# Transformer macaron block: half-step mixture-of-experts FFN, attention, second FFN

A Trainium2 kernel in Tile, and a series of changes to it. Each change is traced through the code, then its result is given.

The kernel keeps x in SBUF as 32 blocks of 128 rows and runs a top-2-of-8 expert FFN with a shared expert, then attention in units of a batch and a group, then a second FFN. A Python clock, Sched, models the engines and decides while tracing when each background generator continues and which engine pick returns; the main thread emits the FFN jobs through Pipe.step and the attention steps. Matmuls use fp16 or float32r high and low parts, or plain float32, and accumulate in PSUM tiles of the tags A, B, AV and M. Expert rows are scattered to DRAM, read back transposed, and their results gathered by combine into x. Python flags such as ready, done, written and mset fix the order of tracing, and semaphores and tile slots follow from that order.

## The inputs

The reference program's inputs, by name, type and shape:

~~~text
L0_attn_x: float32 [8, 512, 128]
L0_attn_Wq: float32 [128, 128]
L0_attn_bq: float32 [128]
L0_attn_Wk: float32 [128, 128]
L0_attn_bk: float32 [128]
L0_attn_Wv: float32 [128, 128]
L0_attn_bv: float32 [128]
L0_attn_Wo: float32 [128, 128]
L0_attn_bo: float32 [128]
L0_ffn_Wg: float32 [128, 8]
L0_ffn_W1: float32 [8, 128, 512]
L0_ffn_b1: float32 [8, 512]
L0_ffn_W2: float32 [8, 512, 128]
L0_ffn_b2: float32 [8, 128]
L0_ffn_Ws1: float32 [128, 512]
L0_ffn_bs1: float32 [512]
L0_ffn_Ws2: float32 [512, 128]
L0_ffn_bs2: float32 [128]
~~~

## The kernel

This version passes the check below. Parts that the changes do not touch are left out, as marked.

~~~python
from contextlib import ExitStack
import concourse.bass as bass
import concourse.tile as tile
from concourse import bass_isa, mybir
from concourse.masks import make_identity
from concourse._compat import with_exitstack
F32 = mybir.dt.float32
F32R = mybir.dt.float32r
F16 = mybir.dt.float16
I32 = mybir.dt.int32
AF = mybir.ActivationFunctionType
ALU = mybir.AluOpType
AX = mybir.AxisListType
PSUM = bass.MemoryType.PSUM
DRAM = bass.MemoryType.DRAM
BUFS = {"A": 2, "B": 2, "AV": 1, "M": 1}
TS = 256
PKF = 1158
XN = 2
XS = 4.0
def rdma(eng, out, in_):
    eng.dma_start(out=out.bitcast(F32), in_=in_.bitcast(F32))
class Until:
    def __init__(self, t):
        self.t = t
def nelem(shape):
    n = 1
    for k in shape:
        n *= k
    return n
# ... lines 31 to 43 left out
class Sched:
    def __init__(self):
        self.c = {"PE": 0.0, "V": 0.0, "S": 0.0, "G": 0.0, "P": 0.0, "D": 0.0}
        self.w, self.r, self.use, self.base, self.ring = {}, {}, {}, {}, {}
        self.bg = []
        self.m = self.busy = False
        self.fin = 0.0
    @property
    def now(self):
        return self.c["PE"]
    def tile(self, t, tag, bufs):
        q = self.ring.setdefault(tag, [])
        n = t.tensor.name
        if len(q) >= bufs:
            self.base[n] = self.use.get(q[-bufs], 0.0)
        q.append(n)
        return t
    def ready(self, ap):
        return max([self.w.get(k, 0.0) for k in region(ap)] + [self.base.get(ap.tensor.name, 0.0)])
    def deps(self, outs, ins, pe=False):
        t = 0.0
        for i in ins:
            for k in region(i):
                t = max(t, self.w.get(k, 0.0))
        for o in outs:
            for k in region(o):
                t = max(t, 0.0 if pe else self.w.get(k, 0.0), self.r.get(k, 0.0), self.base.get(k[0], 0.0))
        return t
    def op(self, key, cost, outs, ins, dma=0):
        c = self.c
        t = max(c[key], self.deps(outs, ins, key == "PE"))
        ro = [k for o in outs for k in region(o)]
        ri = [k for i in ins for k in region(i)]
        c[key] = t + cost
        if dma:
            c["D"] = max(c["D"], min(t, self.now) + 1.0) + dma / 360e3
            e = max(c["D"], t + cost + 0.5 + dma / 360e3) + 1.0
        else:
            e = t + cost + 0.1
        for k in ri:
            self.r[k] = max(self.r.get(k, 0.0), e)
            self.use[k[0]] = max(self.use.get(k[0], 0.0), e)
        for k in ro:
            self.w[k] = e
            self.use[k[0]] = max(self.use.get(k[0], 0.0), e)
        self.fin = max(self.fin, e)
    def spawn(self, gen, gate="VS", prio=3, lim=1.0):
        self.bg.append([self.now, gen, gate, 0.0, lim, prio])
        self.bg.sort(key=lambda e: e[5])
        return gen
    def alive(self, gens):
        return any(t[1] is g for t in self.bg for g in gens)
    LIM = {"V": 1.0, "S": 1.0, "G": 4.0}
    def pump(self):
# ... lines 98 to 101 left out
        c = self.c
        while again:
            again = False
            t = self.now
            for k in "VSGP":
                c[k] = max(c[k], t)
            for e in list(self.bg):
                if e[0] > t or any(c[k] > t + self.LIM[k] * e[4] for k in e[2]):
                    continue
                self.resume(e, t)
                again = True
                break
        self.busy = False
    def fill(self, key, t):
        if self.busy:
            return
# ... lines 118 to 128 left out
    def resume(self, e, t):
        self.fin = 0.0
        d = next(e[1], "end")
        e[3] = max(e[3], self.fin)
        if d == "end":
            self.bg.remove(e)
        elif isinstance(d, Until):
            e[0] = d.t
        elif d:
            e[0] = max(t, e[3]) if self.fin else max(e[3], t + d)
        else:
            e[0] = t
    def idle(self, cond):
        n = 0
        while not cond():
            self.c["PE"] += 0.1
            self.pump()
            n += 1
            assert n < 3000, [(e[1].__name__, round(e[0],1), e[2]) for e in self.bg]
def free(ap):
    return nelem(ap.shape[1:])
class Eng:
    def __init__(self, sched, eng, key):
        self.s, self.e, self.k = sched, eng, key
    def cost(self, name, a, k):
        if "dma" in name:
            return 1.05 if self.k == "G" else 1.24 if k.get("transpose") else 0.48
        if name == "value_load":
            return 0.6
        if name == "partition_all_reduce":
            return 1.0
        o = a[0] if a else k["out"]
        n = free(o)
        if self.k == "PE":
            r = a[2] if name == "matmul" else a[1]
            n = free(r) if name == "matmul" else 128
            d = r.dtype
            if d == F32:
                return max(4 * n, 512) / 2400 / (4 if "tile_position" in k else 1)
            return max(n, 96) / 2400
        if self.k == "V":
            return 0.07 + (6.3 * n if name == "reciprocal" else 1.04 * (free(a[1]) if name in ("tensor_reduce", "bn_stats") else n)) / 1000
        if self.k == "S":
            return 0.24 + 0.5 * n / 1000
        if self.k == "G":
            return 0.1 + 2.3 * n / 1000
        return 0.6
    def __getattr__(self, name):
        f = getattr(self.e, name)
        def call(*a, **k):
            aps = [v for v in a if isinstance(v, bass.AP)]
            kv = {n: (v.ap if isinstance(v, bass.IndirectOffsetOnAxis) else v) for n, v in k.items()}
            kin = [v for n, v in kv.items() if n != "out" and isinstance(v, bass.AP)]
            if name == "value_load":
                outs, ins = [], aps + kin
            elif "accum_out" in k:
                outs, ins = aps[:1] + [k["accum_out"]], aps[1:]
            elif "out" in k:
                outs, ins = [k["out"]], aps + kin
            else:
                outs, ins = aps[:1], aps[1:] + kin
            dma = 0
            if "dma" in name:
                o = min((k["out"], k["in_"]), key=lambda v: nelem(v.shape))
                dma = nelem(o.shape) * mybir.dt.size(o.dtype) * (1.23 if k.get("transpose") else 1.0)
                if k.get("out_offset") is not None:
                    free_w, outs = outs, []
            if self.k in "VS" and not self.s.busy:
                self.s.fill(self.k, self.s.deps(outs, ins))
            self.s.op(self.k, self.cost(name, a, k), outs, ins, dma)
            if name == "indirect_dma_start" and not outs:
                for q in region(free_w[0]):
                    self.s.w[q] = self.s.fin
            r = f(*a, **k)
            if self.k == "PE":
                self.s.pump()
            return r
        return call
@with_exitstack
def macaron_kernel(ctx: ExitStack, tc: tile.TileContext, a, out: bass.AP):
    nc = tc.nc
    sc_ = Sched()
    V, S, G, PE, SP = (Eng(sc_, e, k) for e, k in ((nc.vector, "V"), (nc.scalar, "S"), (nc.gpsimd, "G"), (nc.tensor, "PE"), (nc.sync, "P")))
    spawn, pump, idle = sc_.spawn, sc_.pump, sc_.idle
    IO = bass.IndirectOffsetOnAxis
    cs = ctx.enter_context(tc.tile_pool(name="cst", bufs=1))
    sb = ctx.enter_context(tc.tile_pool(name="sb", bufs=1))
    ps = ctx.enter_context(tc.tile_pool(name="ps", bufs=1, space=PSUM))
    dr = ctx.enter_context(tc.tile_pool(name="drm", bufs=1, space=DRAM))
    def T(shape, name, dt=F32, bufs=1):
        return sc_.tile(sb.tile(shape, dt, name=name, bufs=bufs), name, bufs)
    def P_(shape, name):
        return sc_.tile(ps.tile(shape, F32, name=name, bufs=BUFS[name]), name + "psum", BUFS[name])
    def lockm():
        while sc_.m:
            yield 0.2
        sc_.m = True
    def freem():
        sc_.m = False
    lk = {}
    def take(name, n):
        while lk.get(name, 0) >= n:
            yield 0.2
        lk[name] = lk.get(name, 0) + 1
    def give(name):
        lk[name] -= 1
    def pick(*opts):
        return min(opts, key=lambda o: sc_.c[o[0].k] + o[1])[0]
    x = cs.tile([128, 32, 128], F32, name="x")
    def load_x(g):
        SP.dma_start(out=x[:, 4 * g : 4 * g + 4, :], in_=a["x"][512 * g : 512 * g + 512, :].rearrange("(t p) d -> p t d", p=128))
        xl.add(g)
# ... lines 241 to 243 left out
    ident = cs.tile([128, 128], F32, name="ident")
    make_identity(nc, ident)
    id16 = cs.tile([128, 128], F16, name="id16")
    G.tensor_copy(id16, ident)
    ones = cs.tile([128, 128], F16, name="ones")
    U = cs.tile([128, 128], F16, name="U")
    T8 = cs.tile([128, 2, 160], F16, name="T8")
    E8 = cs.tile([128, 8], F16, name="E8")
    u8 = cs.tile([128, 8, 8], F32, name="u8")
    bs2h = cs.tile([128, 128], F32, name="bs2h")
    ct = {}
    tmp = ExitStack()
    tp = tmp.enter_context(tc.tile_pool(name="tmp", bufs=1))
    def consts():
        G.memset(ones, 1.0)
        G.affine_select(U, ones, [[1, 128]], ALU.is_gt, 0.0, base=0, channel_multiplier=-1)
        ti = tp.tile([128, 2, 160], I32, name="ti")
# ... lines 261 to 265 left out
        ):
            i = tp.tile([128, *w], I32, name=n + "_i")
            G.iota(i, pat, base=base, channel_multiplier=cm)
            f = cs.tile([128, *w], dt, name=n)
# ... lines 270 to 273 left out
        gt = tp.tile([128, 2, 160], F32, name="gt")
# ... lines 275 to 278 left out
        eq = tp.tile([128, 2, 160], F32, name="eq")
# ... lines 280 to 286 left out
    pk = dr.tile([8, 128, PKF], F32, name="pk")
    junk = tp.tile([128, 512], mybir.dt.bfloat16, name="junk")
    spk = cs.tile([128, PKF], F32, name="spk")
    wgh = cs.tile([128, 2, 8], F16, name="wgh")
    wgu = cs.tile([128, 1], F32, name="wgu")
    def prep_loads(which):
        n = 8 if which == "e" else 1
        w1 = tp.tile([128, n, 512], F32, name="w1" + which)
        w2 = tp.tile([128, n, 512], F32, name="w2" + which)
        b1 = tp.tile([128, n, 4], F32, name="b1" + which)
        wg = tp.tile([128, 8], F32, name="wg") if n == 1 else None
        if n == 1:
            S.dma_start(out=w1[:, 0, :], in_=a["ws1"])
            S.dma_start(out=wg, in_=a["wg"])
            S.dma_start(out=b1[:, 0, :], in_=a["bs1"].rearrange("(c p) -> p c", p=128))
            S.dma_start(out=w2[:, 0].rearrange("p (c d) -> p c d", d=128), in_=a["ws2"].rearrange("(c p) d -> p c d", p=128))
            S.dma_start(out=bs2h, in_=a["bs2"].partition_broadcast(128))
        else:
            S.dma_start(out=b1, in_=a["b1"].rearrange("e (c p) -> p e c", p=128))
        return n, w1, w2, b1, wg
    def paced():
        n, w1, w2, b1, wg = le
        def room():
            while sc_.c["D"] > sc_.now + 2.0:
                yield 0.3
# ... lines 312 to 329 left out
    def prep(which, loaded):
        n, w1, w2, b1, wg = loaded
        k = 4 if n == 1 else 3
        mx = tp.tile([128, k, n], F32, name="mx" + which)
# ... lines 334 to 346 left out
        am = tp.tile([128, k, n], F32, name="am" + which)
# ... lines 348 to 357 left out
        m2 = tp.tile([128, nm, n], F32, name="m2" + which)
# ... lines 359 to 367 left out
        ex = tp.tile([128, nm, n], I32, name="ex" + which)
        V.tensor_scalar(ex, m2.bitcast(I32), 0x7F800000, None, ALU.bitwise_and)
        yield 0.2
        sg = tp.tile([128, nm, n], F32, name="sg" + which)
# ... lines 372 to 374 left out
        s1x = tp.tile([128, n], F32, name="s1x" + which)
        V.tensor_scalar(s1x, sg[:, 0, :], XS, None, ALU.mult)
        if n == 1:
            wt = tp.tile([128, 8], F32, name="wgt")
# ... lines 379 to 385 left out
        un = tp.tile([128, n], F32, name="un" + which)
# ... lines 387 to 391 left out
        b1s = tp.tile([128, n, 4], F32, name="b1s" + which)
# ... lines 393 to 415 left out
    def prep_one(e, w1, w2, b1s, sg, un):
        yield from take("pkt", 3)
        t = sc_.tile(tp.tile([128, PKF], F32, name="pkt", bufs=3), "pkt", 3)
        SP.dma_start(out=t[:, 1028:1156], in_=a["b2"][e].partition_broadcast(128))
        for i, wx in ((0, w1), (1, w2)):
            yield from split(t, wx, e, i, sg[:, i, e : e + 1])
        S.copy(t[:, 1024:1028], b1s[:, e, :])
        S.copy(t[:, 1156:1158], un[:, e : e + 1].broadcast_to([128, 2]))
        yield 0.5
        SP.dma_start(out=pk[e], in_=t)
        yield 2.0
        give("pkt")
    MAGIC = float(0x5F3759DF + 0x40000000 - 0x400000)
    def ln_stats(t0, n, res, mul=None, bufs=4):
        bufs = 1 if n > 8 else bufs
        mv = T([128, n, 2], f"ln_mv{n}", bufs=bufs)
        st = T([128, n, 6], f"ln_st{n}", bufs=bufs)
        for i in range(n):
            while (t0 + i) // 4 not in xl:
                yield 0.3
            yield Until(sc_.ready(x[:, t0 + i, :]))
            V.bn_stats(st[:, i, :], x[:, t0 + i, :])
            yield
        for i in range(n):
            V.bn_aggr(mv[:, i, :], st[:, i, :])
            yield
        hv = T([128, n], f"ln_v{n}", bufs=bufs)
        yield 0.2
        V.tensor_scalar(hv, mv[:, :, 1], 1e-5, -0.5, ALU.add, ALU.mult)
        yield 0.2
        y = T([128, n], f"ln_y{n}", bufs=bufs)
        yi = y.bitcast(I32)
        V.tensor_scalar(yi, hv.bitcast(I32), 1, None, ALU.logical_shift_right)
        yield 0.2
        V.tensor_scalar(yi, yi, -1.0, MAGIC, ALU.mult, ALU.add)
        q = T([128, n], f"ln_q{n}", bufs=bufs)
        for k in range(3):
            yield 0.2
            V.tensor_tensor(q, y, y, ALU.mult)
            yield 0.2
            V.tensor_tensor(q, q, hv, ALU.mult)
            yield 0.2
            V.scalar_tensor_tensor(y, q, 1.5, y, ALU.add, ALU.mult)
        if mul:
            yield 0.2
            V.tensor_scalar(y, y, mul, None, ALU.mult)
        res += [mv, y]
        yield 0.2
    def ln_apply(xn, t0, n, mv, y, o=0):
        for i in range(n):
            e = pick((V, 0.2), (G, 0.7))
            e.tensor_scalar(xn[:, i, :], x[:, t0 + i, :], mv[:, o + i, 0:1], y[:, o + i : o + i + 1], ALU.subtract, ALU.mult)
            yield
        yield 0.5
    xra = cs.tile([128, 32, 2, 128], F16, name="xra")
    def addb(g):
        yield 0.1
        xv = x[:, 4 * g : 4 * g + 4, :]
        G.tensor_tensor(xv, xv, bs2h.unsqueeze(1).broadcast_to([128, 4, 128]), ALU.add)
    def stage1(f, g, ln=None):
        if ln is None:
            ln = []
            yield from ln_stats(4 * g, 4, ln, XS)
            ln.append(0)
        mv, y, o = ln
        yield from take("xn", XN)
        xn = T([128, 4, 128], "xn", bufs=XN)
        yield from ln_apply(xn, 4 * g, 4, mv, y, o)
        xr = xra[:, 4 * g : 4 * g + 4]
        S.copy(xr[:, :, 0, :], xn)
        yield 0.9
        e = pick((V, 0.6), (G, 1.3))
        e.tensor_tensor(xr[:, :, 1, :], xn, xr[:, :, 0, :], ALU.subtract)
        give("xn")
        yield 0.5
        if f["xT"] is None:
            SP.dma_start(out=f["xnd"][512 * g : 512 * g + 512, :].rearrange("(t p) d -> p t d", p=128), in_=xr.rearrange("p t h d -> p t (h d)"))
        if f["xT"] is not None:
            yield from lockm()
            pt = P_([128, 512], "M").bitcast(F16).rearrange("p (h t d) -> p h t d", h=2, d=128)
            for t in range(4):
                for h in range(2):
                    PE.transpose(pt[:, h, t, :], xr[:, t, h, :], id16)
            yield 0.3
            xT = sc_.tile(tp.tile([128, 2, 512], F16, name="xTg", bufs=8), "xTg1", 8)
            o = xT.rearrange("p h (t d) -> p h t d", d=128)
            if pick((V, 1.1), (S, 0.8)) is V:
                V.tensor_copy(o, pt)
            else:
                S.copy(o, pt)
            freem()
            f["xT"][g] = xT
        else:
            yield 2.0
            yield from take("xTg", 1)
            xi = T([128, 1024], "xTg", F16, bufs=1)
            SP.dma_start(out=xi, in_=f["xnd"][512 * g : 512 * g + 512, :].rearrange("s (h d) -> (s h) d", d=128), transpose=True)
            xT = xi.rearrange("p (s h) -> p h s", h=2)
        yield 1.0
        yield from lockm()
        pl = P_([128, 4, 8], "M")
        for t in range(4):
            for i, (h, wh) in enumerate(((0, 0), (1, 0), (0, 1))):
                PE.matmul(pl[:, t, :], xT[:, h, bass.ts(t, 128)], wgh[:, wh, :], start=(i == 0), stop=(i == 2))
        yield 0.4
        if f["xT"] is None:
            give("xTg")
        if pick((V, 0.1), (S, 0.3)) is V:
            V.tensor_copy(f["L"][:, 4 * g : 4 * g + 4, :], pl)
        else:
            S.copy(f["L"][:, 4 * g : 4 * g + 4, :], pl)
        freem()
        f["ready"].add(g)
        spawn(addb(g), "G", 6)
    def HT():
        return T([128, 512], "h", bufs=13)
    class Pipe:
        AHEAD = 2
        LAG = 2
        def __init__(self):
            self.jobs = []
            self.n = self.ld = self.wd = 0
            self.d = {}
            self.late = []
            self.pend = []
        def chunk(self, i):
            f, r, k = self.jobs[i]
            if r is None and f["xT"] is not None:
                c = 256 * (k % 2)
                self.d[i] = {"x": f["xT"][k // 2][:, :, c : c + 256]}
                self.ld = i + 1
                return
            m = 1
            while m < 4 and i + m < len(self.jobs) and self.jobs[i + m][1] is r and self.jobs[i + m][2] == k + m:
                m += 1
            if k == 0:
                m = 1
            xx = T([128, 2048], "xx", F16, bufs=3)
            src = f["xnd"] if r is None else r["xs"]
            ins = SP.dma_start(out=xx[:, 0 : 512 * m], in_=src[256 * k : 256 * (k + m), :].rearrange("s (h d) -> (s h) d", d=128), transpose=True).ins
            if r is not None and k == 0:
                for q in r["scat"]:
                    tc.add_manual_dep(ins, q.name, mybir.DependencyInfo(mybir.DependencyClass.Sync, mybir.DependencyReason.DATA), reason="rows scattered")
            for q in range(m):
                self.d[i + q] = {"x": xx[:, 512 * q : 512 * q + 512].rearrange("p (s h) -> p h s", h=2)}
            self.ld = i + m
        def load(self, i):
            f, r, k = self.jobs[i]
            if r is None:
                self.d[i]["wt"] = spk
                return
            er = SP.value_load(r["eid"][0:1, k : k + 1], min_val=0, max_val=7)
            wt = T([128, PKF], "wt", bufs=5)
            SP.dma_start(out=wt, in_=pk[bass.ds(er, 1)].rearrange("o p c -> (o p) c"))
            self.d[i]["wt"] = wt
        def mm1(self, i, fp):
            if i >= len(self.jobs):
                return
            d = self.d[i]
            if fp == 0:
                d["hh"] = HT().bitcast(F16).rearrange("p (c t) -> p c t", t=256)
                d["hl"] = HT().bitcast(F16).rearrange("p (c t) -> p c t", t=256)
            xx, wt, hh, hl = d["x"], d["wt"], d["hh"], d["hl"]
            p = P_([128, 2, 256], "A")
            h32 = HT().rearrange("p (c t) -> p c t", t=256)
            wh = wt.bitcast(F16)
            fcs = (2 * fp, 2 * fp + 1)
            for fc in fcs:
                o = fc * 128
                for n, (off, xp) in enumerate(((0, 0), (0, 1), (512, 0))):
                    PE.matmul(p[:, fc - 2 * fp, :], wh[:, off + o : off + o + 128], xx[:, xp, :], start=(n == 0), stop=(n == 2))
            for fc in fcs:
                S.activation(h32[:, fc - 2 * fp, :], p[:, fc - 2 * fp, :], AF.Relu, bias=wt[:, 1024 + fc : 1025 + fc])
            fs = slice(2 * fp, 2 * fp + 2)
            if pick((V, 0.6), (S, 0.52)) is V:
                V.tensor_copy(hh[:, fs, :], h32)
            else:
                S.copy(hh[:, fs, :], h32)
            pick((V, 0.6), (G, 1.5)).tensor_tensor(hl[:, fs, :], h32, hh[:, fs, :], ALU.subtract)
        def mm2(self, i, t):
            if i not in self.d:
                return
            d = self.d[i]
            if t == 0:
                d["y"] = P_([128, 2, 128], "B")
            hh, hl, wt, y = d["hh"], d["hl"], d["wt"], d["y"]
            wh = wt.bitcast(F16)
            f, r, k = self.jobs[i]
            n = 0
            for fc in range(4):
                for hx, off in ((hh, 1024), (hh, 1536), (hl, 1024)):
                    PE.matmul(y[:, t, :], hx[:, fc, bass.ts(t, 128)], wh[:, off + fc * 128 : off + fc * 128 + 128], start=(n == 0), stop=(n == 11))
                    n += 1
            if t == 0:
                return
            del self.d[i]
            if r is None:
                xv = x[:, 2 * k : 2 * k + 2, :]
                V.scalar_tensor_tensor(xv, y, spk[:, 1156:1157], xv, ALU.mult, ALU.add)
                f["added"].add(k)
            else:
                ys = T([128, 2, 128], "ys", bufs=4)
                V.scalar_tensor_tensor(ys, y, wt[:, 1156:1157], wt[:, 1028:1156].unsqueeze(1).broadcast_to([128, 2, 128]), ALU.mult, ALU.add)
                self.late.append((r, k, ys))
        def flush(self, keep):
            while self.late and (len(self.late) > keep or sc_.ready(self.late[0][2]) <= sc_.now):
                r, k, ys = self.late.pop(0)
                SP.dma_start(out=r["yd"][TS * k : TS * k + TS, :].rearrange("(k p) d -> p k d", p=128), in_=ys)
                if k == r["ntile"] - 1:
                    r["written"] = True
        def feed(self, i):
            n = min(len(self.jobs), i + self.AHEAD + 1)
            while self.wd < n:
                if self.ld <= self.wd:
                    self.chunk(self.wd)
                self.load(self.wd)
                self.wd += 1
                self.flush(1)
        def step(self):
            i = self.n
            if i >= len(self.jobs) and not self.d:
                self.flush(0)
                return False
            self.flush(2)
            if i < len(self.jobs):
                self.feed(i)
                self.mm1(i, 0)
                self.mm1(i, 1)
                self.pend.append(i)
                self.n += 1
            if self.pend and (len(self.pend) > self.LAG or i >= len(self.jobs)):
                q = self.pend.pop(0)
                self.mm2(q, 0)
                self.mm2(q, 1)
            return True
    def route(f, t0, nt, r, tg, xs):
        ntile = (nt * 128 * 2) // TS + 7
        r.update(t0=t0, nt=nt, ntile=ntile)
        r["yd"] = dr.tile([ntile * TS, 128], F32, name="yd" + tg)
        L = f["L"][:, t0 : t0 + nt, :]
# ... lines 656 to 660 left out
        D = 0.25
# ... lines 662 to 682 left out
        M = T(sh, "M", F16)
# ... lines 684 to 686 left out
        W = nt * 8
# ... lines 688 to 768 left out
    def scatter(r):
        for k in range(r["nt"]):
            for s in range(2):
                G.memset(dum, 0.0)
                i = G.indirect_dma_start(
                    out=r["xs"][:], out_offset=IO(ap=r["pi"][:, s, k : k + 1], axis=0),
                    in_=xra[:, r["t0"] + k].rearrange("p h d -> p (h d)"), in_offset=None,
                ).ins
                if r["scat"]:
                    tc.declare_no_dep(i, group=r["tg"], reason="each row is another slot's")
                tc.add_to_no_dep_group(r["tg"], i)
                r["scat"].append(i)
                yield
        r["done"] = True
    def combine(r, t):
        yg = []
        k = t - r["t0"]
        for s in range(2):
            y = T([128, 128], "yg", bufs=10)
            G.indirect_dma_start(out=y[:], out_offset=None, in_=r["yd"][:], in_offset=IO(ap=r["pi"][:, s, k : k + 1], axis=0))
            yg.append(y)
            yield
        yield 4.0
        for s in range(2):
            V.scalar_tensor_tensor(x[:, t, :], yg[s], r["w"][s][:, k : k + 1], x[:, t, :], ALU.mult, ALU.add)
            yield 0.2
    def combines(r, ts, f=None, cap=4):
        while not r.get("written") or "w" not in r:
            yield 0.5
        yield Until(sc_.ready(r["yd"][:]))
        q = []
        for t in ts:
            c = combine(r, t)
            spawn(c, "GV")
            q.append(c)
            while len(q) >= cap:
                yield 0.3
                q = [c for c in q if sc_.alive([c])]
        while q:
            yield 0.3
            q = [c for c in q if sc_.alive([c])]
    def new_ffn(n):
        return {"xnd": dr.tile([4096, 256], F16, name=f"xnd{n}"), "L": T([128, 32, 8], "L"), "ready": set(), "added": set(), "xT": {} if n == 1 else None}
    f1 = new_ffn(1)
    ls = prep_loads("s")
    NA = 12
    r1a, r1b, r2a, r2b = {}, {}, {}, {}
    xsA = dr.tile([(NA + 7) * TS, 256], F16, name="xsA")
    xsB = dr.tile([(32 - NA + 7) * TS, 256], F16, name="xsB")
    dum = cs.tile([1, 1], F32, name="dum")
    zt = tp.tile([128, 512], F16, name="zt")
    V.memset(zt, 0.0)
    def zeros(xs, q=None):
        v = xs.rearrange("(p r) d -> p (r d)", p=128).rearrange("p (n c) -> p n c", c=512)
        n = v.shape[1]
        i, j = (0, n) if q is None else (q * n // 4, (q + 1) * n // 4)
        SP.dma_start(out=v[:, i:j, :], in_=zt.unsqueeze(1).broadcast_to([128, j - i, 512]))
    le = prep_loads("e")
    def lns(t0, n):
        res = []
        yield from ln_stats(t0, n, res, XS)
        for g in range(t0 // 4, (t0 + n) // 4):
            spawn(stage1(f1, g, res + [4 * g - t0]), prio=2 if t0 < NA else 4, lim=1.0 if t0 < NA else 0.7)
    def routes():
        while not {0, 1, 2} <= f1["ready"] or "done" not in ct:
            yield 0.2
        yield from route(f1, 0, NA, r1a, "1a", xsA)
        while len(f1["ready"]) < 8:
            yield 0.2
        yield from route(f1, NA, 32 - NA, r1b, "1b", xsB)
    def halve():
        yield 8.0
        G.tensor_scalar(bs2h, bs2h, 0.5, None, ALU.mult)
    spawn(routes(), prio=1)
    spawn(lns(0, 8), prio=2)
    ps_ = spawn(prep("s", ls), prio=2)
    spawn(halve())
    spawn(consts())
    spawn(paced(), "", prio=2)
    spawn(lns(8, 4), prio=2)
    spawn(lns(12, 20), prio=4, lim=0.7)
    pe_ = spawn(prep("e", le), prio=3, lim=0.7)
    p = Pipe()
    idle(lambda: not sc_.alive([ps_]))
    shared = list(range(16))
    def more(f, rs):
        for r in list(rs):
            if "done" in r:
                rs.remove(r)
                p.jobs += [(f, r, i) for i in range(r["ntile"])]
                return True
            break
        if shared and shared[0] // 2 in f["ready"]:
            p.jobs.append((f, None, shared.pop(0)))
            return True
        return False
    def run(f, rs, left=0, extra=None):
        while rs or shared or len(p.jobs) - p.n > left:
            while len(p.jobs) - p.n <= p.AHEAD + 2 and more(f, rs):
                pass
            if p.n < len(p.jobs):
                p.step()
            else:
                n = len(p.jobs)
                idle(lambda: more(f, rs))
    todo = [r1a]
    while todo or sc_.alive([pe_]) or shared:
        while len(p.jobs) - p.n <= p.AHEAD + 2 and more(f1, [] if sc_.alive([pe_]) else todo):
            pass
        if p.n < len(p.jobs):
            p.step()
        else:
            idle(lambda: more(f1, [] if sc_.alive([pe_]) else todo))
    tmp.close()
    at = ctx.enter_context(tc.tile_pool(name="att", bufs=1))
    def TA(shape, name, dt=F32, bufs=1):
        return sc_.tile(at.tile(shape, dt, name=name, bufs=bufs), name, bufs)
    w = {}
    for n in ("wq", "wk", "wv", "wo"):
        w[n] = cs.tile([128, 128], F32, name=n)
        SP.dma_start(out=w[n], in_=a[n])
    for n in ("bq", "bk"):
        w[n] = cs.tile([128, 1], F32, name=n)
        SP.dma_start(out=w[n], in_=a[n].rearrange("(p o) -> p o", o=1))
    bvc = cs.tile([128, 1], F32, name="bvc")
    bo4 = cs.tile([128, 128], F32, name="bo4")
    SP.dma_start(out=bvc, in_=a["bv"].rearrange("(p o) -> p o", o=1))
    SP.dma_start(out=bo4, in_=a["bo"].partition_broadcast(128))
    scale = float(1.0 / (8 ** 0.5))
    onr = at.tile([2, 512], F32R, name="onr")
    NKZ = 3
    kz = [at.tile([128, 4, 512], F32R, name=f"kz{i}") for i in range(NKZ)]
    vz = [at.tile([128, 33, 32], F32, name=f"vz{i}") for i in range(3)]
    qd = [dr.tile([512, 512], F32R, name=f"qd{b}") for b in range(8)]
    kd = [dr.tile([384, 512], F32R, name=f"kd{b}") for b in range(8)]
    sd = [dr.tile([16, 512], F32, name=f"sd{b}") for b in range(8)]
    rd = [dr.tile([16, 512], F32, name=f"rd{b}") for b in range(8)]
    def att_init():
# ... lines 907 to 910 left out
        yield 3.0
        S.copy(onr, o)
        for i in range(NKZ):
            for j in range(4):
                S.copy(kz[i][:, j, :], z)
                yield Until(sc_.now + 1.0)
        for b in range(8):
# ... lines 918 to 933 left out
        freem()
    def qkv(b):
        ln = []
        yield from ln_stats(4 * b, 4, ln)
        yield from take("xn", XN)
        xn = T([128, 4, 128], "xn", bufs=XN)
        yield from ln_apply(xn, 4 * b, 4, *ln)
        while sc_.alive([ai]):
            yield 0.3
        xv = x[:, 4 * b : 4 * b + 4, :]
        G.tensor_tensor(xv, xv, bo4.unsqueeze(1).broadcast_to([128, 4, 128]), ALU.add)
        yield from lockm()
        pt = P_([128, 512], "M")
        for t in range(4):
            PE.transpose(pt[:, bass.ts(t, 128)], xn[:, t, :], ident)
        give("xn")
        yield 0.3
        xt = T([128, 512], "xt", bufs=1)
        S.copy(xt, pt)
        freem()
        yield 0.8
        for nm, dd in (("q", qd[b]), ("k", kd[b])):
            yield from lockm()
            p = P_([128, 512], "M")
            PE.matmul(p, w["w" + nm], xt, start=True, stop=True)
            yield 0.3
            f = TA([128, 512], "qf", bufs=1)
            S.activation(f, p, AF.Identity, bias=w["b" + nm])
            hi = TA([128, 512], "qhi", F32R, bufs=2)
            S.activation(hi, p, AF.Identity, bias=w["b" + nm])
            freem()
            lo = TA([128, 512], "qlo", F32R, bufs=2)
            yield 1.3
            G.tensor_tensor(lo, f, hi.bitcast(F32), ALU.subtract)
            his, los = ((0, 1), 2) if nm == "q" else ((0, 2), 1)
            for s in his:
                rdma(SP, dd[128 * s : 128 * s + 128, :], hi)
            yield 2.0
            rdma(SP, dd[128 * los : 128 * los + 128, :], lo)
        while vfree[0] < b - 3:
            yield 0.3
        yield from lockm()
        p = P_([128, 512], "M")
        for t in range(4):
            PE.matmul(p[:, bass.ts(t, 128)], xt[:, bass.ts(t, 128)], w["wv"], start=True, stop=True)
        yield 0.4
        vo = vz[b % 3][:, 0:32].rearrange("p (c h) (d t s) -> p c h t d s", c=4, t=2, s=2)[:, :, :, :, :, 0]
        vi = p.rearrange("p (c h t d) -> p c h t d", c=4, t=2, d=8)
        if pick((V, 0.6), (S, 0.5)) is V:
            V.tensor_copy(vo, vi)
        else:
            S.copy(vo, vi)
        freem()
# ... lines 987 to 989 left out
    def load_unit(u):
        b, g = units[u]
        t = TA([128, 512], "qs", F32R, bufs=4)
        rdma(SP, t, qd[b].rearrange("(p g) q -> p g q", g=4)[:, g, :])
        for j in range(4):
            rdma(SP, kz[u % NKZ][j : 96 : 4, j, :], kd[b].rearrange("(s j g) q -> s j g q", j=4, g=4)[:, j, g, :])
        qs[u] = t
# ... lines 997 to 1014 left out
    def b_step(u, c, j):
        pb = P_([128, 512], "B")
        PE.matmul(pb, kz[u % NKZ][:, j, bass.ts(c, 128)], qs[u], start=True, stop=True)
        e = HT()
        S.activation(e, pb, AF.Exp, scale=scale)
        return e
    def av_step(u, c, pts, av):
        b, g = units[u]
        for j in range(4):
            h = 16 * c + 4 * j + g
            o = (h // 2) * 32 + (h % 2) * 2
            PE.matmul(
                av[32 * j : 32 * j + 32, :], vz[b % 3].rearrange("p a b -> p (a b)")[:, o : o + 32], pts[j],
                start=(c == 0), stop=(c == 3), tile_position=(0, 32 * j), skip_group_check=True,
            )
    def av_end(u, av, raw):
        b, g = units[u]
        e = TA([128, 512], "ave", bufs=2)
        S.copy(e, av)
        yield 1.0
        SP.dma_start(out=raw[32 * g : 32 * g + 32, :], in_=e[0:128:4, :])
        SP.dma_start(out=sd[b][4 * g : 4 * g + 4, :], in_=e[1:128:32, :])
        if g == 3:
            spawn(out_proj(b, raw))
    def out_proj(b, raw):
# ... lines 1040 to 1054 left out
        for t in range(4):
            PE.matmul(p[:, bass.ts(t, 128)], raw[:, bass.ts(t, 128)], w["wo"], start=True, stop=True)
        yield 0.4
        xf = x[:, 4 * b : 4 * b + 4, :].rearrange("p a b -> p (a b)")
# ... lines 1059 to 1062 left out
    NU = len(units)
    AA = 6
    mxs = {}
    pas = [None]
    def a_next(s, j):
        u, t = divmod(s, 4)
        if u >= NU:
            return
        if t == 0 and j == 0:
            mxs[u] = TA([128, 4, 4], "mx", bufs=3)
        if j % 2 == 0:
            pas[0] = P_([128, 2, 512], "A")
        PE.matmul(pas[0][:, j % 2, :], qs[u][:, bass.ts(t, 128)], kz[u % NKZ][:, j, :], start=True, stop=True)
        if j % 2:
            V.tensor_reduce(mxs[u][:, j - 1 : j + 1, t], pas[0], AX.X, ALU.max)
        if t == 3 and j == 3:
            spawn(m_step(u, mxs.pop(u)), "", 0)
    ai = spawn(att_init(), "S", 1, 2.5)
    done = set()
    combd = set()
    def all_combines():
        for b in range(8):
            yield from combines(r1a if b < 3 else r1b, range(4 * b, 4 * b + 4))
            combd.add(b)
    def all_qkv():
        for b in range(8):
            while b not in combd:
                yield 0.3
            yield from qkv(b)
            done.add(b)
    spawn(all_combines(), "GV")
    spawn(all_qkv())
    run(f1, [r1b], 6)
    idle(lambda: 0 in done)
    load_unit(0)
    load_unit(1)
    f2 = new_ffn(2)
    for s in range(AA):
        p.step()
        for j in range(4):
            a_next(s, j)
            pump()
    while p.step():
        pass
    p.flush(0)
    def route2():
        while len(f2["ready"]) < 5:
            yield 0.5
        yield from route(f2, 0, 20, r2a, "2a", xsB)
        while len(f2["ready"]) < 8:
            yield 0.5
        yield from route(f2, 20, 12, r2b, "2b", xsA)
    spawn(route2())
    raws = {}
    prev = None
    for s in range(4 * NU + 1):
        u, c = divmod(s, 4)
        if s < 4 * NU:
            b, g = units[u]
            if c == 0 and g == 0:
                raws[b] = TA([128, 512], "raw", bufs=2)
            if c == 0 and u + 2 < NU:
                idle(lambda: units[u + 2][0] in done)
                load_unit(u + 2)
            if c == 0:
                idle(lambda: u in mset)
            pts = []
            for j in range(4):
                pts.append(b_step(u, c, j))
                a_next(s + AA, j)
                pump()
        if prev is not None:
            pu, pc, ppts = prev
            if pc == 0:
                av = P_([128, 512], "AV")
            av_step(pu, pc, ppts, av)
            if pc == 3:
                pb, pg = units[pu]
                spawn(av_end(pu, av, raws[pb]), "", 0)
                if pg == 3:
                    vfree[0] = pb
# ... lines 1144 to 1147 left out
    def finish():
        yield from combines(r2a, range(20), cap=6)
        yield from combines(r2b, range(20, 32), cap=6)
    def stores():
        for k in range(16):
            while k not in f2["added"] or k not in comb:
                yield 0.3
            yield 1.0
            SP.dma_start(out=out[256 * k : 256 * k + 256, :].rearrange("(t p) d -> p t d", p=128), in_=x[:, 2 * k : 2 * k + 2, :])
    fi = spawn(finish(), "")
    run(f2, [r2a, r2b])
    while p.step():
        pass
    idle(lambda: not sc_.alive([fi]))
    for k in range(16):
        SP.dma_start(out=out[256 * k : 256 * k + 256, :].rearrange("(t p) d -> p t d", p=128), in_=x[:, 2 * k : 2 * k + 2, :])
_NAMES = {
    "x": "L0_attn_x", "wq": "L0_attn_Wq", "bq": "L0_attn_bq", "wk": "L0_attn_Wk", "bk": "L0_attn_bk",
    "wv": "L0_attn_Wv", "bv": "L0_attn_bv", "wo": "L0_attn_Wo", "bo": "L0_attn_bo",
    "wg": "L0_ffn_Wg", "w1": "L0_ffn_W1", "b1": "L0_ffn_b1", "w2": "L0_ffn_W2", "b2": "L0_ffn_b2",
    "ws1": "L0_ffn_Ws1", "bs1": "L0_ffn_bs1", "ws2": "L0_ffn_Ws2", "bs2": "L0_ffn_bs2",
}
def kernel(**inputs):
# ... lines 1171 to 1177 left out
    for short, name in _NAMES.items():
# ... lines 1179 to 1191 left out
        args[short] = nc.dram_tensor(f"in_{short}", v.shape, _mybir.dt.from_np(v.dtype), kind="ExternalInput").ap()
    out = nc.dram_tensor("out_0", (4096, 128), _mybir.dt.float32, kind="ExternalOutput").ap()
# ... lines 1194 to 1199 left out
~~~

## The check

Each version is built for the chip and then run in the instruction-level simulator with its race detector on. The run must end, and the outputs must be finite and agree with the reference within bounds. A version can fail by a data race (a PSUM bank conflict among them), a semaphore race, a deadlock, NaN or inf, wrong values, a read of memory that it has not written, or a refusal by the build. The simulator fills memory that was never written with NaN and refuses most reads of bytes that still belong to an earlier tile. Tile gives a tile its slot at its first write; tiles of one tag take their slots in the order in which the code first writes them, while other ready work may be reordered; a deadlock over slots is found when the kernel is built.

## Change 1, to the kernel above

~~~diff
--- before.py
+++ after.py
@@ -159,19 +159,29 @@
             return 1.0
         o = a[0] if a else k["out"]
         n = free(o)
+        ptr = sum(isinstance(v, bass.AP) for v in a[2:4]) if name in ("tensor_scalar", "scalar_tensor_tensor") else 0
+        if name == "scalar_tensor_tensor":
+            ptr = isinstance(a[2], bass.AP)
         if self.k == "PE":
-            r = a[2] if name == "matmul" else a[1]
-            n = free(r) if name == "matmul" else 128
-            d = r.dtype
-            if d == F32:
+            if name != "matmul":
+                return 0.107
+            n = free(a[2])
+            if a[2].dtype == F32:
                 return max(4 * n, 512) / 2400 / (4 if "tile_position" in k else 1)
             return max(n, 96) / 2400
         if self.k == "V":
-            return 0.07 + (6.3 * n if name == "reciprocal" else 1.04 * (free(a[1]) if name in ("tensor_reduce", "bn_stats") else n)) / 1000
+            if name == "reciprocal":
+                return 0.07 + 6.3 * n / 1000
+            if name in ("tensor_reduce", "bn_stats"):
+                n = free(a[1])
+            fast = name == "tensor_copy" and a[1].space != PSUM
+            return 0.065 + (0.06 if ptr else 0) + (0.53 if fast else 1.04) * n / 1000
         if self.k == "S":
-            return 0.24 + 0.5 * n / 1000
+            return 0.06 + 0.89 * n / 1000 if name == "copy" else 0.236 + 0.48 * n / 1000
         if self.k == "G":
-            return 0.1 + 2.3 * n / 1000
+            if name == "memset":
+                return 0.035 + 0.83 * n / 1000
+            return 0.13 + (6.6 if ptr == 2 else 3.3 if name == "tensor_copy" else 2.05) * n / 1000
         return 0.6
     def __getattr__(self, name):
         f = getattr(self.e, name)
@@ -459,32 +469,40 @@
         if mul:
             yield 0.2
             V.tensor_scalar(y, y, mul, None, ALU.mult)
-        res += [mv, y]
-        yield 0.2
-    def ln_apply(xn, t0, n, mv, y, o=0):
+        yield 0.2
+        nb = T([128, n], f"ln_nb{n}", bufs=bufs)
+        V.scalar_tensor_tensor(nb, mv[:, :, 0], -1.0, y, ALU.mult, ALU.mult)
+        res += [mv, y, nb]
+        yield 0.2
+    def ln_apply(xn, t0, n, mv, y, nb, o=0):
         for i in range(n):
-            e = pick((V, 0.2), (G, 0.7))
+            e = pick((V, 0.26), (S, 0.3), (G, 1.0))
+            if e is S:
+                S.activation(xn[:, i, :], x[:, t0 + i, :], AF.Identity, scale=y[:, o + i : o + i + 1], bias=nb[:, o + i : o + i + 1])
+                yield
+                continue
             e.tensor_scalar(xn[:, i, :], x[:, t0 + i, :], mv[:, o + i, 0:1], y[:, o + i : o + i + 1], ALU.subtract, ALU.mult)
             yield
         yield 0.5
     xra = cs.tile([128, 32, 2, 128], F16, name="xra")
-    def addb(g):
+    def addb(f, g):
         yield 0.1
         xv = x[:, 4 * g : 4 * g + 4, :]
         G.tensor_tensor(xv, xv, bs2h.unsqueeze(1).broadcast_to([128, 4, 128]), ALU.add)
+        f["b"].add(g)
     def stage1(f, g, ln=None):
         if ln is None:
             ln = []
             yield from ln_stats(4 * g, 4, ln, XS)
             ln.append(0)
-        mv, y, o = ln
+        mv, y, nb, o = ln
         yield from take("xn", XN)
         xn = T([128, 4, 128], "xn", bufs=XN)
-        yield from ln_apply(xn, 4 * g, 4, mv, y, o)
+        yield from ln_apply(xn, 4 * g, 4, mv, y, nb, o)
         xr = xra[:, 4 * g : 4 * g + 4]
         S.copy(xr[:, :, 0, :], xn)
         yield 0.9
-        e = pick((V, 0.6), (G, 1.3))
+        e = pick((V, 0.6), (G, 1.2))
         e.tensor_tensor(xr[:, :, 1, :], xn, xr[:, :, 0, :], ALU.subtract)
         give("xn")
         yield 0.5
@@ -526,7 +544,7 @@
             S.copy(f["L"][:, 4 * g : 4 * g + 4, :], pl)
         freem()
         f["ready"].add(g)
-        spawn(addb(g), "G", 6)
+        spawn(addb(f, g), "G", 6)
     def HT():
         return T([128, 512], "h", bufs=13)
     class Pipe:
@@ -587,11 +605,11 @@
             for fc in fcs:
                 S.activation(h32[:, fc - 2 * fp, :], p[:, fc - 2 * fp, :], AF.Relu, bias=wt[:, 1024 + fc : 1025 + fc])
             fs = slice(2 * fp, 2 * fp + 2)
-            if pick((V, 0.6), (S, 0.52)) is V:
+            if pick((V, 0.34), (S, 0.52)) is V:
                 V.tensor_copy(hh[:, fs, :], h32)
             else:
                 S.copy(hh[:, fs, :], h32)
-            pick((V, 0.6), (G, 1.5)).tensor_tensor(hl[:, fs, :], h32, hh[:, fs, :], ALU.subtract)
+            pick((V, 0.6), (G, 1.2)).tensor_tensor(hl[:, fs, :], h32, hh[:, fs, :], ALU.subtract)
         def mm2(self, i, t):
             if i not in self.d:
                 return
@@ -808,7 +826,7 @@
             yield 0.3
             q = [c for c in q if sc_.alive([c])]
     def new_ffn(n):
-        return {"xnd": dr.tile([4096, 256], F16, name=f"xnd{n}"), "L": T([128, 32, 8], "L"), "ready": set(), "added": set(), "xT": {} if n == 1 else None}
+        return {"xnd": dr.tile([4096, 256], F16, name=f"xnd{n}"), "L": T([128, 32, 8], "L"), "ready": set(), "added": set(), "b": set(), "xT": {} if n == 1 else None}
     f1 = new_ffn(1)
     ls = prep_loads("s")
     NA = 12
@@ -1086,7 +1104,7 @@
             combd.add(b)
     def all_qkv():
         for b in range(8):
-            while b not in combd:
+            while b not in combd or b not in f1["b"]:
                 yield 0.3
             yield from qkv(b)
             done.add(b)
@@ -1158,7 +1176,7 @@
     run(f2, [r2a, r2b])
     while p.step():
         pass
-    idle(lambda: not sc_.alive([fi]))
+    idle(lambda: not sc_.bg)
     for k in range(16):
         SP.dma_start(out=out[256 * k : 256 * k + 256, :].rearrange("(t p) d -> p t d", p=128), in_=x[:, 2 * k : 2 * k + 2, :])
 _NAMES = {
~~~

The change refits the cost model, lets ln_apply run on the scalar engine with a new bias tile nb, and makes qkv and the final stores wait for addb. Two things are to be checked: whether nb equals minus the mean times y at y's final scale wherever ln_apply uses it, and whether every idle condition, including an empty sc_.bg, is eventually met.

`nb` is written as `mv[:, :, 0]` times -1.0 times `y`, after the three Newton rounds and after `V.tensor_scalar(y, y, mul, None, ALU.mult)`; no later line writes `y`. It carries `XS` in `lns` and `stage1` and no factor in `qkv`. The Trainium skill's page "ScalarE: Activation LUTs" gives func(scale * in + bias), so the new branch yields x*y - mean*y, the other branch's (x - mean)*y. `lns` passes `res + [4 * g - t0]`, `stage1` unpacks four, `qkv` expands three with `o` 0, and both operands use column `o + i`.

`lns(0, 8)`, `lns(8, 4)` and `lns(12, 20)` spawn `stage1` for g 0 to 7, and each spawns `addb(f1, g)`, so `f1["b"]` receives all eight. `addb` waits for its 0.1 of modelled time and for the G gate, and `idle` advances the clock until both allow it.

At the last `idle`, `run(f2, [r2a, r2b])` has taken the jobs of `r2b`, which `route2` routes only after all eight `f2["ready"]` are set, and `step` has drained with `flush(0)`, so both `written` flags stand. `finish`, its `combine` children and each `addb` therefore end; `stores` is never spawned, and `all_combines` and `all_qkv` ended when the units found the last batch in `done`. `sc_.bg` empties, and the final DMAs follow every `addb`.

Verdict: it passes the check.

Result: the version passed the check.

## Change 2, on top of change 1

~~~diff
--- before.py
+++ after.py
@@ -79,7 +79,7 @@
             c["D"] = max(c["D"], min(t, self.now) + 1.0) + dma / 360e3
             e = max(c["D"], t + cost + 0.5 + dma / 360e3) + 1.0
         else:
-            e = t + cost + 0.1
+            e = t + cost + (0.2 if key == "PE" else 0.13)
         for k in ri:
             self.r[k] = max(self.r.get(k, 0.0), e)
             self.use[k[0]] = max(self.use.get(k[0], 0.0), e)
@@ -167,7 +167,7 @@
                 return 0.107
             n = free(a[2])
             if a[2].dtype == F32:
-                return max(4 * n, 512) / 2400 / (4 if "tile_position" in k else 1)
+                return 0.235 if "tile_position" in k else max(4 * n, 512) / 2400
             return max(n, 96) / 2400
         if self.k == "V":
             if name == "reciprocal":
~~~

The change raises the modelled completion delay of engine instructions and sets a fixed modelled cost for float32 matmuls that carry tile_position. Two things are to be checked: whether the emission order that follows from the new times lets every tile of the rings h, wt and xx get its slot, and whether each Python-side flag still orders a producer's instructions before its consumer's.

The new numbers enter only `Sched.op` and `Eng.cost`; a 512-column `av_step` matmul goes from 2048/2400/4 = 0.213 to 0.235. `Pipe.step` emits `feed(i)`, `mm1(i)`, then `mm2(i - 2)`, whatever the clock says. At `feed(i)` the unfinished `wt` tiles are those of jobs i-2, i-1, i and i+1 plus the new i+2: five of five slots. `xx` is last read in `mm1`, so jobs i to i+2 in separate chunks use three of three. `mm1` takes four `h` tiles; `hh` and `hl` of two waiting jobs add four, eight of 13. Attention holds four from `b_step` and four in `ppts`, again eight. These counts run over jobs and steps, so each of these rings gets its slots.

Each flag is set behind its producer in the same code: `done.add(b)` after `qkv`, `f["b"].add(g)` after the add, `combd.add(b)` after `combines` has seen its children end, `r["written"]` after the last `SP.dma_start` of `yd`. Consumers poll the flag. A later clock moves the moment at which a generator resumes, and the order of producer and consumer stays.

Verdict: it passes the check.

Result: the version passed the check.

## Change 3, to the kernel above

~~~diff
--- before.py
+++ after.py
@@ -565,7 +565,7 @@
                 self.d[i]["wt"] = spk
                 return
             er = SP.value_load(r["eid"][0:1, k : k + 1], min_val=0, max_val=7)
-            wt = T([128, PKF], "wt", bufs=5)
+            wt = T([128, PKF], "wt", bufs=4)
             SP.dma_start(out=wt, in_=pk[bass.ds(er, 1)].rearrange("o p c -> (o p) c"))
             self.d[i]["wt"] = wt
         def mm1(self, i, fp):
@@ -880,6 +880,7 @@
         else:
             idle(lambda: more(f1, [] if sc_.alive([pe_]) else todo))
     tmp.close()
+    run(f1, [r1b], 99)
     at = ctx.enter_context(tc.tile_pool(name="att", bufs=1))
     def TA(shape, name, dt=F32, bufs=1):
         return sc_.tile(at.tile(shape, dt, name=name, bufs=bufs), name, bufs)
~~~

The change cuts the wt ring from five buffers to four and adds a call run(f1, [r1b], 99) between tmp.close() and the opening of the att pool. Two things are to be checked: whether a new wt load can always get its slot given the mm2 reads that feed precedes, and whether r1b, passed to two run calls, leaves r1b["yd"] correct for every combine.

At step i, `feed(i)` loads up to job i+2, and `mm2(i - 2)` is emitted at the step's end. The `wt` tiles of jobs i-2, i-1, i and i+1 fill four slots, so the load for i+2 waits for job i-2's last reader, `V.scalar_tensor_tensor(ys, y, wt[:, 1156:1157], ...)`. That reader needs `hh` and `hl` from two steps back, a B tile whose earlier holders are already read, and a `ys` slot freed by a store that `flush` emitted before this load. `mm1(i)` ahead of it needs `wt` of job i, already loaded. None of them needs job i+2's `wt` or anything that SP issues behind its load, so the wait likely ends.

The new call has `left` 99 and returns once `more` has appended `r1b`'s 20 + 7 = 27 jobs. The later `run(f1, [r1b], 6)` has a fresh list, finds `"done"` still set and appends the 27 again. Both passes read the same `xsB`, `eid` and `pk`; `route2` reuses `xsB` only after `while p.step()` has drained them. They store equal rows to `r1b["yd"]`, ordered against the gathers by tracked accesses. Routed jobs never add to `x`; `combine` does, once per block.

Verdict: it passes the check.

Result: the version passed the check.
